# A change to a kernel

A Trainium2 kernel in raw Bass. Each change is traced through the code before it is run; then its result is given, and at the end why.

## The inputs

From the reference program:

~~~python
kernel_name = 'mk_gnn_ffn_d2_gnn_r8_4e29ac'
~~~

The reference program's inputs, by name, type and shape:

~~~text
x: float32 [1250, 512]
src: int32 [41250]
dst: int32 [41250]
edge_weight: float32 [41250]
L0_gnn_W: float32 [512, 512]
L0_ffn_ln1_g: float32 [512]
L0_ffn_ln1_b: float32 [512]
L0_ffn_wq: float32 [512, 512]
L0_ffn_wk: float32 [512, 512]
L0_ffn_wv: float32 [512, 512]
L0_ffn_wo: float32 [512, 512]
L0_ffn_ln2_g: float32 [512]
L0_ffn_ln2_b: float32 [512]
L0_ffn_wr: float32 [512, 64]
L0_ffn_w1: float32 [64, 512, 256]
L0_ffn_b1: float32 [64, 256]
L0_ffn_w2: float32 [64, 256, 512]
L0_ffn_b2: float32 [64, 512]
L1_gnn_W_l: float32 [512, 512]
L1_gnn_b_l: float32 [512]
L1_gnn_W_r: float32 [512, 512]
L1_gnn_gamma: float32 [512]
L1_gnn_beta: float32 [512]
L1_ffn_Wr: float32 [512, 8]
L1_ffn_W1: float32 [8, 512, 256]
L1_ffn_b1: float32 [8, 256]
L1_ffn_W2: float32 [8, 256, 512]
L1_ffn_b2: float32 [8, 512]
~~~

## The kernel

This version passes the check below. Parts that the changes do not touch are left out, as marked.

~~~python
from contextlib import ExitStack
import concourse.bass as bass
from concourse import mybir
F32 = mybir.dt.float32
BF16 = mybir.dt.bfloat16
I16 = mybir.dt.int16
U16 = mybir.dt.uint16
I32 = mybir.dt.int32
U32 = mybir.dt.uint32
ALU = mybir.AluOpType
ACT = mybir.ActivationFunctionType
AX = mybir.AxisListType
N = 1250
D = 512
P = 125
NT = N // P
KD = D // 128
# ... lines 18 to 26 left out
WINDOWS = -(-N // WD)
LAST_WINDOW = N - WD
# ... lines 29 to 31 left out
DH = D // NH
SCALE = DH ** -0.5
TOP = 2
E0, F0 = 64, 256
WS = 8
EARLY = 5
CAP = 2 * (N * TOP // E0)
E1, F1 = 8, 256
BR = 128
# ... lines 41 to 48 stand in the diff
    def __init__(self, engine, semaphore, at):
        self.engine, self.semaphore, self.at = engine, semaphore, at
    def __call__(self, instruction):
        self.at[0] += 1
        instruction.then_inc(self.semaphore, 1)
        self.engine.wait_ge(self.semaphore, self.at[0])
# ... lines 55 to 69 left out
def keep_busy(pe, T, bank, n):
    ones = T.ones_bf[:, 0:128]
    for _ in range(n):
        pe.matmul(T.ps[:, bank, :].rearrange("p (t e) -> p t e", t=4), ones, ones.unsqueeze(1).to_broadcast([P, 4, 128]),
                  start=True, stop=True)
def transpose_group(pe, T, rows, ready, S, use, g, first=0, banks=8):
# ... lines 76 to 78 left out
    for k in range(KD):
# ... lines 80 to 82 left out
        for t in range(t0, t0 + n):
            last = pe.transpose(T.ps[:, first + j % banks, (t - t0) * P:(t - t0 + 1) * P],
                                rows[:, t, k * 128:(k + 1) * 128], T.ident[:P, :P])
        last.then_inc(S.tiles_turned, 1)
def copy_group(act, T, out, S, use, g, first=0, banks=8):
# ... lines 88 to 98 left out
def row_moments(dve, link, T, rows, t, var_ready):
    link(dve.bn_stats(T.stats[:], rows[:, t, :]))
    link(dve.bn_aggr(T.moments[:, t, :], T.stats[:]))
    dve.tensor_scalar(T.spread[:, t:t + 1], T.moments[:, t, 1:2], EPS, None, ALU.add).then_inc(var_ready, 1)
# ... lines 103 to 106 left out
def normalize(dve, link, T, out, rows, t, gain=None, shift=None):
# ... lines 108 to 111 left out
    link(dve.scalar_tensor_tensor(out=out[:, t, :], in0=rows[:, t, :], scalar=T.moments[:, t, 0:1], in1=gain,
                                  op0=ALU.subtract, op1=ALU.mult))
# ... lines 114 to 125 left out
        link(dve.scalar_tensor_tensor(out=T.hi_f, in0=T.src_f, scalar=float(k * P), in1=T.hi_f,
                                      op0=ALU.is_ge, op1=ALU.add))
# ... lines 128 to 138 left out
    for a, columns in enumerate((T.lo_col, T.hi_col, T.dst_col, T.w_col)):
# ... lines 140 to 143 left out
    link(dve.scalar_tensor_tensor(out=T.hi_col, in0=T.hi_col, scalar=float(WD), in1=T.dst_col,
                                  op0=ALU.mult, op1=ALU.add))
    dve.sem_inc(S.columns_ready, 1)
def turn_edges(pe, T, S):
    pe.wait_ge(S.prep_done, 1)
    for a, rows in enumerate((T.lo_row, T.hi_f, T.dst_f, T.wgt)):
# ... lines 150 to 152 left out
    pe.transpose(T.ps[0:1, 5, NCH:NCH + NG], T.group_max, T.ident[:NG, :NG]).then_inc(S.prep_transposed, 1)
def graph_convolution(nc, T, S, A):
# ... lines 155 to 157 left out
    def visits(engine, name, body, before=None, after=None, peel=True):
# ... lines 159 to 185 left out
    with nc.Block() as block:
        @block.gpsimd
        def _(pool):
            pool.memset(T.ident[:], 0.0).then_inc(S.const_pool, 1)
# ... lines 190 to 233 left out
        def _(dve):
# ... lines 235 to 238 left out
            for i in range(PAIRS):
# ... lines 240 to 242 left out
                for t in (2 * i, 2 * i + 1):
                    dve.wait_ge(S.rows_std, t + 1)
                    normalize(dve, link, T, T.rows_a, T.x, t).then_inc(S.z_rows, 1)
# ... lines 246 to 250 left out
            def next_window():
                every = T.base_all.unsqueeze(2).to_broadcast([EC, NG, CJ])
                dve.tensor_tensor(T.rel_col, T.dst_col, every, ALU.subtract).then_inc(S.pass_step, 1)
                dve.tensor_scalar(T.base_now, T.base_all, float(LAST_WINDOW), -1.0, ALU.min, ALU.add).then_inc(S.pass_step, 1)
            def next_cells(done):
                dve.wait_ge(S.pass_step, done + 1)
                dve.scalar_tensor_tensor(out=T.rel_col, in0=T.rel_col, scalar=float(WD - 1), in1=T.rel_col,
                                         op0=ALU.subtract, op1=ALU.mult).then_inc(S.pass_step, 1)
# ... lines 259 to 262 left out
            def begin_pass(r):
# ... lines 264 to 266 left out
                dve.tensor_scalar(T.base_row[:], T.base_all[0:1, :], float(LAST_WINDOW), None, ALU.min).then_inc(S.pass_step, 1)
                dve.scalar_tensor_tensor(out=T.cell_col, in0=T.rel_col, scalar=0.0, in1=T.cell_any,
                                         op0=ALU.is_le, op1=ALU.mult).then_inc(S.pass_step, 1)
                dve.wait_ge(S.pass_step, r * STEPS + 6)
            starts = [dve.alloc_register(f"counts_start{b}") for b in range(2)]
            def add_counts(sums, seen, i):
                dve.wait_ge(S.ct_added, seen + (i + 2))
                dve.tensor_tensor(sums, sums, products(i % 2), ALU.add).then_inc(S.ct_added, 1)
# ... lines 275 to 290 left out
            def end_pass(seen):
# ... lines 292 to 298 left out
                dve.tensor_scalar(T.base_all, T.base_all, float(WD), None, ALU.add).then_inc(S.pass_step, 1)
# ... lines 300 to 310 left out
            def residual(t):
                dve.wait_ge(S.agg_done, t + 1)
                dve.scalar_tensor_tensor(out=T.x[:, t, :], in0=T.ps[:P, t % 2, :], scalar=0.0, in1=T.x[:, t, :],
                                         op0=ALU.max, op1=ALU.add).then_inc(S.agg_used, 1)
# ... lines 315 to 328 left out
        def _(act):
# ... lines 330 to 343 left out
            def product_row(t):
                act.wait_ge(S.z_done, t + 1)
                act.activation(T.rows_a[:, t, :], T.ps[:P, t % 2, :], ACT.Copy).then_inc(S.z_copied, 1)
# ... lines 347 to 366 left out
            def copy_weights(i, seen):
                act.wait_ge(S.products_done, seen + (i + 3))
                act.wait_ge(S.at_added, seen + (i + 1))
                act.activation(T.copied[:, i % 2, :], T.ps[:P, 2 + i % 2, 0:WC], ACT.Copy).then_inc(S.weights_copied, 1)
# ... lines 371 to 393 left out
        def _(pe):
            def turn(i):
                pe.wait_ge(S.z_rows, 2 * i + 2)
                for h in range(2):
                    if i > 0:
                        pe.wait_ge(S.tiles_copied, 2 * i + h - 1)
                    for k in (2 * h, 2 * h + 1):
                        for t in (2 * i, 2 * i + 1):
                            c0 = (2 * (k - 2 * h) + t - 2 * i) * P
# ... lines 403 to 474 left out
def choose(dve, link, T, experts, chosen, gap_ready):
# ... lines 476 to 488 left out
    dve.tensor_tensor(T.onehot[:, TOP, :, 0:experts], T.onehot[:, 0, :, 0:experts], T.onehot[:, 1, :, 0:experts],
                      ALU.add).then_inc(chosen, 1)
# ... lines 491 to 505 left out
def positions(dve, link, T, experts):
    for j in range(TOP):
        for b in range(2):
            last = dve.tensor_tensor(T.picked[:, 5 * b:5 * b + 5, 0:experts], T.onehot[:, j, 5 * b:5 * b + 5, 0:experts],
                                     T.ps[:P, 2 + b, 0:5 * experts].rearrange("p (t e) -> p t e", t=5), ALU.mult)
        link(last)
        link(dve.tensor_reduce(T.position[:, :, j], T.picked[:, :, 0:experts], AX.X, ALU.add))
def gate_rows(dve, link, T, experts, ready):
    dve.tensor_tensor(T.picked[:, :, 0:experts], T.onehot[:, 0, :, 0:experts],
                      T.gate[:, :, 0].unsqueeze(2).to_broadcast([P, NT, experts]), ALU.mult)
    link(dve.tensor_tensor(T.gate_rows[:, :, 0:experts], T.onehot[:, 1, :, 0:experts],
                           T.gate[:, :, 1].unsqueeze(2).to_broadcast([P, NT, experts]), ALU.mult))
    dve.tensor_tensor(T.gate_rows[:, :, 0:experts], T.gate_rows[:, :, 0:experts], T.picked[:, :, 0:experts], ALU.add)\
       .then_inc(ready, 1)
def place_in_rows(dve, T, rows, row, ready):
    dve.tensor_tensor(T.place_rows[:], T.row_iota[:, 0:rows].unsqueeze(1).to_broadcast([P, NT * TOP, rows]),
                      row[:].rearrange("p t j -> p (t j)").unsqueeze(2).to_broadcast([P, NT * TOP, rows]),
                      ALU.is_equal).then_inc(ready, 1)
def place_tiles(dve, T, place, columns):
    for j in range(TOP):
        last = dve.tensor_tensor(T.place_columns[:, j, :, 1, :], place[:, j, :, 0:columns],
                                 T.tile_iota[:].unsqueeze(2).to_broadcast([P, NT, columns]), ALU.mult)
    return last
def place_partitions(act, T, place, columns, ready):
    for j in range(TOP):
        act.activation(T.place_columns[:, j, :, 0, :], place[:, j, :, 0:columns], ACT.Copy, scale=T.part_number[:])\
           .then_inc(ready, 1)
def make_table(pe, T, bank, rows, columns):
    for t in range(NT):
        for j in range(TOP):
            last = pe.matmul(T.ps[:rows, bank, 0:2 * columns], T.place_rows[:, t * TOP + j, :],
# ... lines 537 to 539 left out
def make_choices(pe, T, bank, rows, place, columns):
    for t in range(NT):
        last = pe.matmul(T.ps[:rows, bank, 0:columns], T.place_rows[:, t * TOP + 1, :], place[:, 1, t, 0:columns],
                         start=(t == 0), stop=(t == NT - 1))
    return last
def token_ids(dve, link, T, bank, rows, columns):
# ... lines 546 to 556 stand in the diff
    sp.dma_start(T.ew2[slot], A.L0_ffn_w2[bass.ds(e, 1)].rearrange("o (k p) n -> p (o k) n", k=F0 // 128))\
      .then_inc(S.ew_loaded[slot], 16)
def gate_matrices(act, T, t, before, ready):
    if t >= 2:
        act.wait_ge(before, t - 1)
    for j in range(TOP):
        last = act.activation(T.diagonal[:, t % 2, j, :], T.ident[:P, :P], ACT.Copy, scale=T.gate[:, t, j:j + 1])
    last.then_inc(ready, 1)
def gated_sum(pe, T, t, bank, gates_t, biases, rows):
    pe.matmul(T.ps[:P, bank, :], gates_t[:, t * P:(t + 1) * P], biases, start=True, stop=False)
    for j in range(TOP):
        last = pe.matmul(T.ps[:P, bank, :], T.diagonal[:, t % 2, j, :], rows[j][:, t, :], start=False, stop=(j == TOP - 1))
    return last
def projections(nc, T, S, A):
    with nc.Block() as block:
        @block.sync
        def _(sp):
            sp.dma_start(T.w_v, A.L0_ffn_wv.rearrange("(k p) n -> p k n", k=KD)).then_inc(S.wv_loaded, 16)
            spare = NB - 4 * FOURS
# ... lines 576 to 582 stand in the diff
            for weights, loaded in ((T.w_b, S.wq_loaded), (T.w_a, S.wk_loaded)):
                if j > 0:
                    pe.wait_ge(S.partial_degrees, 1)
                    for c, (c0, n) in enumerate(CHUNKS):
                        last = pe.matmul(T.ps[:, 5 + c, 0:n], T.ones[:P, :], T.rdeg[:P, c0:c0 + n], start=True, stop=True)
                    last.then_inc(S.degrees_done, 1)
                pe.wait_ge(loaded, 16)
                for m in range(KD):
                    for c0, n in CHUNKS:
                        if j >= 5:
                            pe.wait_ge(S.proj_copied, j - 4)
                        for k in range(KD):
                            last = pe.matmul(T.ps[:, j % 5, 0:n], weights[:, k, m * 128:(m + 1) * 128],
                                             T.feats[:, k, c0:c0 + n], start=(k == 0), stop=(k == KD - 1))
# ... lines 597 to 599 left out
            for t in range(NT):
# ... lines 601 to 604 left out
                for k in range(KD):
                    last = pe.matmul(T.ps[:P, (j + t) % 5, :], T.feats[:, k, t * P:(t + 1) * P], T.w_v[:, k, :],
# ... lines 607 to 609 left out
        def _(dve):
            link = Chain(dve, S.dve_chain, T.dve_at)
            dve.tensor_reduce(T.rdeg[:P, :], T.ct.rearrange("p k n -> p n k"), AX.X, ALU.add).then_inc(S.partial_degrees, 1)
            dve.wait_ge(S.degrees_done, 1)
            for c, (c0, n) in enumerate(CHUNKS):
                last = dve.tensor_scalar(T.rdeg[:, c0:c0 + n], T.ps[:, 5 + c, 0:n], 1.0, None, ALU.max)
# ... lines 616 to 621 left out
        def _(act):
            j = 0
            for out in (T.qt, T.kt):
                for m in range(KD):
                    for c0, n in CHUNKS:
                        act.wait_ge(S.proj_done, j + 1)
                        act.activation(out[:, m, c0:c0 + n], T.ps[:, j % 5, 0:n], ACT.Copy).then_inc(S.proj_copied, 1)
                        j += 1
def attention(nc, T, S, A):
# ... lines 631 to 648 left out
    place_of = {u: i for i, u in enumerate(uses)}
    spare = [u for u in uses if u[0] not in IN_SCORES]
    spare_place = {u: i for i, u in enumerate(spare)}
    act_count = {u: i + 1 for i, u in enumerate(act_order)}
    dve_count = {u: i + 1 for i, u in enumerate(dve_order)}
# ... lines 654 to 662 left out
    def wait_filled(engine, use):
        engine.wait_ge(S.bank_filled, place_of[use] + 1)
    with nc.Block() as block:
# ... lines 666 to 676 stand in the diff
                m, t = steps[n]
                if n == 0:
                    pe.wait_ge(S.pads_ready, 2)
                else:
                    pe.wait_ge(S.exp_done, 2 * n)
                for c, (c0, width) in enumerate(CHUNKS):
                    if kept(n - 2):
                        wait_emptied(pe, ((1, 2, INVERSE)[c], n - 2))
                    for h in range(2):
                        b = DH * h
                        last = pe.matmul(T.ps[:P, 3 * h + c, 0:width], T.qt[b:b + DH, m, t * P:(t + 1) * P],
                                         T.kt[b:b + DH, m, c0:c0 + width], start=True, stop=True)
                        if c == len(CHUNKS) - 2 and h == 0 or c == len(CHUNKS) - 1:
                            last.then_inc(S.scores_done, 1)
            def turn(n, g):
                for i, (h, t) in enumerate(TURNS_OF[g]):
                    last = pe.transpose(T.ps[:P, bank_of((g, n)), i * P:(i + 1) * P],
                                        T.probs[2 * (n % 2) + h][:, t * P:(t + 1) * P], T.ident[:P, :P])
                last.then_inc(S.bank_filled, 1)
            def turns(n):
# ... lines 697 to 709 left out
                pe.transpose(T.ps[:, bank_of((INVERSE, n)), 0:P],
                             T.inverse_rows[:, n % 2, :], T.ident[:P, :P])\
# ... lines 712 to 732 left out
        def empty_turned(engine, copy, n, g, emptied):
            wait_filled(engine, (g, n))
            bank = T.ps[:P, bank_of((g, n)), 0:4 * P]
            if g == 2:
                copy(T.probs_t[:, n % 2, :, 8 * P:N], bank.rearrange("k (h c) -> k h c", h=2)).then_inc(emptied, 1)
            else:
                h, t = TURNS_OF[g][0]
                copy(T.probs_t[:, n % 2, h, t * P:(t + 4) * P], bank).then_inc(emptied, 1)
# ... lines 741 to 767 left out
        def _(dve):
            link = Chain(dve, S.dve_chain, T.dve_at)
            def first_maximum(n):
# ... lines 771 to 775 left out
                dve.tensor_scalar(T.neg_max[:, slot:slot + 1], T.last_max[:, n % 2:n % 2 + 1], T.row_max[:, slot:slot + 1],
                                  -SCALE, ALU.max, ALU.mult).then_inc(S.max_ready, 1)
# ... lines 778 to 790 left out
            def output(n):
# ... lines 792 to 794 left out
                dve.tensor_tensor(T.ot[:, m, t * P:(t + 1) * P], T.ps[:, bank_of((VALUES, n)), 0:P], T.inverse_t[:, n % 2, :],
                                  ALU.mult).then_inc(S.dve_emptied, 1)
# ... lines 797 to 809 left out
def first_router(nc, T, S, A):
    with nc.Block() as block:
        @block.tensor
        def _(pe):
# ... lines 814 to 846 left out
            make_table(pe, T, 7, CAP, E0).then_inc(S.table_made, 1)
            make_choices(pe, T, 1, CAP, T.onehot, E0).then_inc(S.table_made, 1)
# ... lines 849 to 853 left out
        def _(act):
# ... lines 855 to 859 left out
            for b in range(2):
                act.activation(T.logits[:, 5 * b:5 * b + 5, 0:E0],
                               T.ps[:P, 6 + b, 0:5 * E0].rearrange("p (t e) -> p t e", t=5), ACT.Copy).then_inc(S.logits_ready, 1)
# ... lines 863 to 867 left out
            for b in range(3):
                n = min(4, NT - 4 * b)
                act.activation(T.gates_t[:, 4 * b * P:(4 * b + n) * P], T.ps[:E0, 4 + b, 0:n * P], ACT.Copy)
        @block.vector
        def _(dve):
            link = Chain(dve, S.dve_chain, T.dve_at)
            def added(t):
                dve.wait_ge(S.wo_done, t + 1)
                dve.tensor_tensor(T.rows_b[:, t, :], T.ps[:P, t % 2, :], T.rows_b[:, t, :], ALU.add).then_inc(S.wo_used, 1)
                dve.wait_ge(S.wo_used, t + 1)
                row_moments(dve, link, T, T.rows_b, t, S.rows_var)
            def normalized(t):
                dve.wait_ge(S.rows_std, 1 * NT + t + 1)
                normalize(dve, link, T, T.rows_a, T.rows_b, t, T.affine[:, 2, :], T.affine[:, 3, :])\
# ... lines 882 to 896 left out
            place_in_rows(dve, T, CAP, T.position, S.placed)
            keep, row = T.keep, T.scratch
            link(dve.tensor_scalar(keep[:], T.position[:], float(CAP), None, ALU.is_lt))
            link(dve.tensor_tensor(T.gate[:], T.gate[:], keep[:], ALU.mult))
            link(dve.tensor_scalar(row[:], T.position[:], float(CAP - 1), None, ALU.min))
            link(dve.scalar_tensor_tensor(out=row[:], in0=T.expert[:], scalar=float(CAP), in1=row[:],
                                          op0=ALU.mult, op1=ALU.add))
            dve.tensor_copy(T.row_i[:], row[:])
# ... lines 905 to 912 stand in the diff
                sp.dma_start(T.affine[:, 2 + i, :], v.rearrange("(o d) -> o d", o=1).to_broadcast([P, D]))\
                  .then_inc(S.affine_loaded, 16)
            sp.dma_start(T.w_r, A.L0_ffn_wr.rearrange("(k p) e -> p k e", k=KD)).then_inc(S.wr_loaded, 16)
# ... lines 916 to 918 left out
            for p0, p1 in ((0, 120), (120, P)):
                sp.dma_start(A.rows0.rearrange("(t p) d -> p t d", t=NT)[p0:p1], T.rows_a[p0:p1]).then_inc(S.rows_stored, 16)
            sp.wait_ge(S.rows_stored, 32)
        @block.gpsimd
        def _(pool):
            for t in range(NT):
                pool.wait_ge(S.wo_used, t + 1)
                pool.tensor_tensor(T.x[:, t, :], T.x[:, t, :], T.rows_b[:, t, :], ALU.add)
# ... lines 927 to 929 left out
def gather_rows(pool, T, rows, slots, parts, loops, ids_ready, turned, loaded):
    def column(q, r):
        pool.tensor_copy(T.ex_ids[:parts, r % 4:r % 4 + 1], T.ids[:parts, bass.ds(q * 4 + r, 1)]).then_inc(ids_ready, 1)
    def gather(q, r, last=False):
# ... lines 934 to 937 left out
        pool.indirect_dma_start(slots[:parts, r % 2, :], None, rows,
                                bass.IndirectOffsetOnAxis(ap=T.ex_ids[:parts, r % 4:r % 4 + 1], axis=0),
                                bounds_check=N - 1, oob_is_err=False)\
# ... lines 941 to 949 left out
def first_experts(nc, T, S, A):
    FK = F0 // 128
    PEEL, SLOTS, LAG = 4, 4, 6
# ... lines 953 to 963 left out
    with nc.Block() as block:
        @block.sync
        def _(sp):
            sp.dma_start(T.eb1_rows, A.L0_ffn_b1).then_inc(S.columns_loaded, 16)
            for i, v in enumerate((A.L1_gnn_b_l, A.L1_gnn_gamma, A.L1_gnn_beta)):
                sp.dma_start(T.feature_rows[i * KD:(i + 1) * KD], v.rearrange("(m p) -> m p", m=KD)).then_inc(S.columns_loaded, 16)
            for slot in range(SLOTS):
# ... lines 971 to 977 left out
            sp.dma_start(T.w_a, A.L1_gnn_W_l.rearrange("(m p) n -> p m n", m=KD)).then_inc(S.wl_loaded, 16)
            sp.dma_start(T.w_b, A.L1_gnn_W_r.rearrange("(m p) n -> p m n", m=KD)).then_inc(S.wl_loaded, 16)
            sp.dma_start(T.b2_rows, A.L0_ffn_b2).then_inc(S.b2_loaded, 16)
# ... lines 981 to 991 stand in the diff
                if e >= SLOTS:
                    pool.wait_ge(S.ex_turned, e - SLOTS + 1)
                pool.indirect_dma_start(T.ex[:CAP, e % SLOTS, :], None, A.rows0,
                                        bass.IndirectOffsetOnAxis(ap=T.ids[:CAP, e:e + 1], axis=0),
                                        bounds_check=N - 1, oob_is_err=False).then_inc(S.ex_loaded[e % SLOTS], 16)
            def scatter(e):
# ... lines 998 to 1009 stand in the diff
        def _(pe):
            def turn(q, r):
                wait_count(pe, S.ex_loaded[r % SLOTS], q, 16 * WS // SLOTS, 16 * (r // SLOTS + 1))
                wait_count(pe, S.ex_turned_copied, q, WS, r - 1)
                for k in range(KD):
                    last = pe.transpose(T.ps[:, r % 2, k * CAP:(k + 1) * CAP], T.ex[:CAP, r % SLOTS, k * 128:(k + 1) * 128],
                                        T.ident[:CAP, :CAP])
                last.then_inc(S.ex_turned, 1)
            def hidden(q, r):
# ... lines 1019 to 1021 left out
                for f in range(FK):
                    for k in range(KD):
                        last = pe.matmul(T.ps[:, 2 + r % 2, f * CAP:(f + 1) * CAP],
# ... lines 1025 to 1027 left out
            def output(q, r):
                wait_count(pe, S.eh_ready, q, WS, r + 1)
                wait_count(pe, S.ey_copied, q, WS, r - 1)
                for f in range(FK):
                    last = pe.matmul(T.ps[:CAP, 4 + r % 2, :], T.eh[:, r % 2, f, :], T.ew2[r % WS][:, f, :],
                                     start=(f == 0), stop=(f == FK - 1))
# ... lines 1034 to 1036 left out
                if not is_last(q, r):
                    turn(q, r + 1)
                if not isinstance(q, int) or WS * q + r > 0:
                    output(q, r - 1)
# ... lines 1041 to 1047 stand in the diff
            output(LOOPS, (E0 - 1) - WS * LOOPS)
            banks = (6, 7, 0, 1, 2, 3, 4, 5)
            pe.wait_ge(S.wl_loaded, 32)
            pe.wait_ge(S.eh_ready, E0)
            for i, w in enumerate((T.w_a, T.w_b)):
                for k in range(KD):
                    bank = banks[KD * i + k]
                    if bank >= 4 and i > 0:
                        pe.wait_ge(S.ey_copied, E0)
                    for m in range(KD):
                        last = pe.transpose(T.ps[:, bank, m * 128:(m + 1) * 128], w[:, m, k * 128:(k + 1) * 128], T.ident[:])
# ... lines 1059 to 1063 left out
                    pe.wait_ge(S.bias_added, t - 1)
                pe.matmul(T.ps[:P, 6 + t % 2, :], T.gates_t[:, t * P:(t + 1) * P], T.b2_rows, start=True, stop=True)\
                  .then_inc(S.bias_done, 1)
        @block.scalar
# ... lines 1068 to 1074 stand in the diff
                wait_count(act, S.eh_done, q, WS, r + 1)
                wait_count(act, S.ey_done, q, WS, r - 1)
                for f in range(FK):
                    last = act.activation(T.eh[:, r % 2, f, :], T.ps[:, 2 + r % 2, f * CAP:(f + 1) * CAP],
                                          ACT.Gelu_apprx_tanh, bias=T.eb1[:, f, bass.ds(q * WS + r, 1)])
# ... lines 1080 to 1082 left out
            for i in range(2):
                for k in range(KD):
                    act.wait_ge(S.wl_turned, KD * i + k + 1)
                    act.activation(T.wl_t[:, i, k, :], T.ps[:, banks[KD * i + k], :], ACT.Copy).then_inc(S.wl_copied, 1)
        @block.vector
        def _(dve):
            def turned(q, r):
                wait_count(dve, S.ex_turned, q, WS, r + 1)
                wait_count(dve, S.eh_done, q, WS, r - 1)
                dve.tensor_copy(T.ex_t[:, r % 2], T.ps[:, r % 2, 0:KD * CAP].rearrange("p (k c) -> p k c", k=KD))\
                   .then_inc(S.ex_turned_copied, 1)
            def output(q, r):
                wait_count(dve, S.ey_done, q, WS, r + 1)
                wait_count(dve, S.ey_stored[r % SLOTS], q, 16 * WS // SLOTS, 16 * (r // SLOTS))
                dve.tensor_copy(T.ey[:CAP, r % SLOTS, :], T.ps[:CAP, 4 + r % 2, :]).then_inc(S.ey_copied, 1)
            def step(q, r):
                if not is_last(q, r):
# ... lines 1100 to 1105 stand in the diff
            for t in range(NT):
                dve.wait_ge(S.bias_done, t + 1)
                dve.tensor_tensor(T.x[:, t, :], T.ps[:P, 6 + t % 2, :], T.x[:, t, :], ALU.add).then_inc(S.bias_added, 1)
def second_convolution(nc, T, S, A):
    rows = (T.rows_a, T.rows_c)
    with nc.Block() as block:
        @block.tensor
        def _(pe):
            keep_busy(pe, T, 7, 12)
            for t in range(NT):
# ... lines 1116 to 1122 stand in the diff
                last.then_inc(S.moe_done, 1)
                for g in groups_after(t):
                    transpose_group(pe, T, T.rows_a, S.conv_rows, S, 2, g, 2, 6)
            pe.wait_ge(S.tiles_copied, turns_before(3))
            pe.wait_ge(S.ct_ready, NT)
            for m in range(KD):
                for c, (c0, n) in enumerate(CHUNKS):
# ... lines 1130 to 1132 left out
                    for k in range(NT):
                        last = pe.matmul(T.ps[:, j % 8, 0:n], T.rows_a[:, k, m * 128:(m + 1) * 128],
                                         T.ct_f[:, k, c0:c0 + n], start=(k == 0), stop=(k == NT - 1))
                    last.then_inc(S.sums_done, 1)
            for m in range(KD):
                for c, (c0, n) in enumerate(CHUNKS):
# ... lines 1139 to 1143 left out
                    for k in range(KD):
                        pe.matmul(T.ps[:, j % 8, 0:n], T.wl_t[:, 1, k, m * 128:(m + 1) * 128],
                                  T.feats[:, k, c0:c0 + n], start=(k == 0), stop=False)
                    if j == 0:
                        pe.wait_ge(S.means_ready, KD * 3)
                    for k in range(KD):
                        last = pe.matmul(T.ps[:, j % 8, 0:n], T.wl_t[:, 0, k, m * 128:(m + 1) * 128],
                                         T.means[:, k, c0:c0 + n], start=False, stop=(k == KD - 1))
# ... lines 1152 to 1155 left out
            for t in range(NT):
                if t >= 8:
                    pe.wait_ge(S.conv_added, t - 7)
                for m in range(KD):
                    last = pe.transpose(T.ps[:P, t % 8, m * 128:(m + 1) * 128], T.conv[:, m, t * P:(t + 1) * P], T.ident[:])
                last.then_inc(S.conv_turned, 1)
        @block.scalar
        def _(act):
            def counts(t):
                act.activation(T.ct_f[:, t], T.ct[:, t], ACT.Copy).then_inc(S.ct_ready, 1)
# ... lines 1166 to 1188 left out
        def _(dve):
            link = Chain(dve, S.dve_chain, T.dve_at)
            def add(t):
                dve.wait_ge(S.moe_done, t + 1)
                dve.tensor_tensor(T.x[:, t, :], T.ps[:P, t % 2, :], T.x[:, t, :], ALU.add).then_inc(S.moe_added, 1)
                dve.wait_ge(S.moe_added, t + 1)
                row_moments(dve, link, T, T.x, t, S.rows_var)
            def normalized(t):
                dve.wait_ge(S.rows_std, 2 * NT + t + 1)
                normalize(dve, link, T, T.rows_a, T.x, t).then_inc(S.conv_rows, 1)
# ... lines 1199 to 1209 left out
            for m in range(KD):
# ... lines 1211 to 1216 left out
                dve.tensor_scalar(T.bn_std[:, m:m + 1], T.bn_moments[:, m, 1:2], EPS, None, ALU.add).then_inc(S.bn_var, 1)
# ... lines 1218 to 1222 left out
            for t in range(NT):
                dve.wait_ge(S.conv_turned, t + 1)
                dve.tensor_tensor(T.x[:, t, :], T.ps[:P, t % 8, :], T.x[:, t, :], ALU.add).then_inc(S.conv_added, 1)
def second_router(nc, T, S, A):
    with nc.Block() as block:
# ... lines 1228 to 1240 left out
        def _(pe):
# ... lines 1242 to 1259 left out
            make_table(pe, T, 7, BR, NB).then_inc(S.table_made, 1)
# ... lines 1261 to 1283 left out
        def _(dve):
# ... lines 1285 to 1331 left out
            place_tiles(dve, T, T.place, NB).then_inc(S.placed, 1)
# ... lines 1333 to 1336 left out
            dve.wait_ge(S.table_made, 3)
            token_ids(dve, link, T, 7, BR, NB)
def second_experts(nc, T, S, A):
    FK = F1 // 128
# ... lines 1341 to 1354 left out
    with nc.Block() as block:
# ... lines 1356 to 1432 left out
        def _(dve):
# ... lines 1434 to 1437 left out
            def hidden(q, r):
# ... lines 1439 to 1441 left out
                dve.tensor_tensor(T.rh_sum[:, r % 2, :], T.ps[:, 2 + r % 2, 0:F1],
                                  T.b1_of[:, bass.ds(e, 1), :].rearrange("p o f -> p (o f)"), ALU.add).then_inc(S.rh_summed, 1)
# ... lines 1444 to 1457 left out
def finish(nc, T, S, A):
    rows = (T.rows_a, T.rows_d)
    with nc.Block() as block:
# ... lines 1461 to 1472 left out
        def _(pe):
            pe.wait_ge(S.b2_loaded, 32)
            for t in range(NT):
# ... lines 1476 to 1479 left out
                gated_sum(pe, T, t, t % 8, T.gates_t1, T.b2_rows1, rows).then_inc(S.moe1_done, 1)
        @block.vector
        def _(dve):
            for t in range(NT):
                dve.wait_ge(S.moe1_done, t + 1)
                dve.tensor_tensor(T.x[:, t, :], T.ps[:P, t % 8, :], T.x[:, t, :], ALU.add).then_inc(S.out_ready, 1)
        @block.sync
        def _(sp):
            for t in range(NT):
                sp.wait_ge(S.out_ready, t + 1)
                for p0, p1 in ((0, 120), (120, P)):
                    sp.dma_start(A.out[t * P + p0:t * P + p1], T.x[p0:p1, t, :]).then_inc(S.out_stored, 16)
            sp.wait_ge(S.out_stored, 32 * NT)
def semaphores_by_name(semaphores):
    S = Named()
    S.tiles_copied, S.tiles_turned = semaphores("tiles_copied tiles_turned")
    S.const_pool, S.edges_loaded, S.ident_ready = semaphores("const_pool edges_loaded ident_ready")
    S.x_loaded = semaphores(" ".join(f"x_loaded{i}" for i in range(NT // 2)))
    S.starts_ready, S.sums_cleared = semaphores("starts_ready sums_cleared")
    S.wq_loaded, S.affine_loaded = semaphores("wq_loaded affine_loaded")
    S.w0_loaded = semaphores(" ".join(f"w0_loaded{i}" for i in range(2)))
    S.prep_done, S.prep_transposed, S.columns_ready = semaphores("prep_done prep_transposed columns_ready")
    S.dve_chain, S.rows_var, S.rows_std = semaphores("dve_chain rows_var rows_std")
    S.z_rows, S.z_done, S.z_copied = semaphores("z_rows z_done z_copied")
    S.at_added, S.ct_added, S.pass_step = semaphores("at_added ct_added pass_step")
    S.counts_done, S.weighted_ready, S.sources_ready = semaphores("counts_done weighted_ready sources_ready")
    S.products_done, S.cells_ready, S.weights_copied = semaphores("products_done cells_ready weights_copied")
    S.ew_loaded = semaphores(" ".join(f"ew_loaded{i}" for i in range(WS)))
    S.wk_loaded, S.agg_used, S.agg_done = semaphores("wk_loaded agg_used agg_done")
    S.attn_rows, S.xf_var, S.xf_std = semaphores("attn_rows xf_var xf_std")
    S.wv_loaded, S.rows_filled, S.partial_degrees = semaphores("wv_loaded rows_filled partial_degrees")
    S.degrees_done, S.proj_copied, S.proj_done = semaphores("degrees_done proj_copied proj_done")
    S.wo_loaded, S.exp_done, S.scores_done = semaphores("wo_loaded exp_done scores_done")
    S.pads_ready, S.bank_filled, S.act_emptied = semaphores("pads_ready bank_filled act_emptied")
    S.dve_emptied, S.v_copied = semaphores("dve_emptied v_copied")
    S.v_done, S.max_ready, S.inverse_ready = semaphores("v_done max_ready inverse_ready")
    S.wr_loaded, S.wo_used, S.wo_done = semaphores("wr_loaded wo_used wo_done")
    S.x2_rows, S.logits_done, S.chosen = semaphores("x2_rows logits_done chosen")
    S.counted, S.placed, S.table_made = semaphores("counted placed table_made")
    S.gates_ready, S.gates_turned = semaphores("gates_ready gates_turned")
    S.logits_ready, S.gap_ready = semaphores("logits_ready gap_ready")
    S.gap_exp, S.rows_stored = semaphores("gap_exp rows_stored")
    S.columns_loaded, S.ey_done, S.wl_loaded = semaphores("columns_loaded ey_done wl_loaded")
    S.b2_loaded, S.ex_turned = semaphores("b2_loaded ex_turned")
    S.ex_turned_copied, S.eh_ready, S.eh_done = semaphores("ex_turned_copied eh_ready eh_done")
    S.ey_copied, S.columns_turned, S.eb1_ready = semaphores("ey_copied columns_turned eb1_ready")
    S.wl_turned, S.wl_copied, S.moe_added = semaphores("wl_turned wl_copied moe_added")
    S.diagonals_ready, S.moe_done, S.conv_rows = semaphores("diagonals_ready moe_done conv_rows")
    S.ct_ready, S.means_ready, S.sums_done = semaphores("ct_ready means_ready sums_done")
    S.conv_relu, S.conv_done, S.conv_normed = semaphores("conv_relu conv_done conv_normed")
    S.conv_added, S.conv_turned = semaphores("conv_added conv_turned")
    S.bn_var, S.bn_root = semaphores("bn_var bn_root")
    [S.bn_ready] = semaphores("bn_ready")
    S.ex_loaded = semaphores(" ".join(f"ex_loaded{i}" for i in range(4)))
    S.ey_stored = semaphores(" ".join(f"ey_stored{i}" for i in range(4)))
    S.bias_done, S.bias_added = semaphores("bias_done bias_added")
    S.y_gathered = semaphores(" ".join(f"y_gathered{i}" for i in range(NT // 2)))
    S.y1_gathered = semaphores(" ".join(f"y1_gathered{i}" for i in range(NT // 2)))
    [S.w12_loaded] = semaphores("w12_loaded")
    S.b11_loaded, S.f_rows = semaphores("b11_loaded f_rows")
    S.rx_ids_ready, S.rx_turned = semaphores("rx_ids_ready rx_turned")
    S.rx_copied, S.rh_summed, S.rh_done = semaphores("rx_copied rh_summed rh_done")
    S.rh_ready, S.rh_copied, S.rh_turned = semaphores("rh_ready rh_copied rh_turned")
    S.ry_copied, S.ry_done, S.ry_last = semaphores("ry_copied ry_done ry_last")
    S.moe1_done, S.diagonals1_ready, S.out_ready = semaphores("moe1_done diagonals1_ready out_ready")
    [S.out_stored] = semaphores("out_stored")
    [S.ones_bf_ready] = semaphores("ones_bf_ready")
    S.partitions_placed, S.blocks_placed = semaphores("partitions_placed blocks_placed")
    S.rx_loaded = semaphores(" ".join(f"rx_loaded{i}" for i in range(2)))
    S.ry_stored = semaphores(" ".join(f"ry_stored{i}" for i in range(2)))
    return S
def program(nc, A):
    with ExitStack() as stack:
        def sbuf(name, shape, dtype=F32):
            return stack.enter_context(nc.sbuf_tensor("b_" + name, shape, dtype))[:]
        def semaphores(names):
# ... lines 1556 to 1562 stand in the diff
        T.dve_at = [0]
        T.ps = stack.enter_context(nc.psum_tensor("ps", [128, 8, 512], F32))
        T.x = sbuf("x", [P, NT, D])
        T.ident = sbuf("ident", [128, 128])
        T.before = sbuf("before", [P, P], BF16)
        T.ones_bf = sbuf("ones_bf", [P, 128], BF16)
        T.ones = sbuf("ones", [128, 128])
        T.expert_iota = sbuf("expert_iota", [P, E0])
        T.block_iota = sbuf("block_iota", [BR, NB])
        T.row_starts = sbuf("row_starts", [BR, BLOCKS])
        T.part_number = sbuf("part_number", [P, 1])
        T.tile_iota = sbuf("tile_iota", [P, NT])
        T.ids_low = sbuf("ids_low", [128, E0])
        T.ids = sbuf("ids", [128, E0], I32)
        T.ex_ids = sbuf("ex_ids", [128, 4], I32)
        T.stats = sbuf("stats", [P, 6])
        T.moments = sbuf("moments", [P, NT, 2])
        T.spread, T.std, T.rstd, T.gap = (sbuf(n, [P, NT]) for n in ("spread", "std", "rstd", "gap"))
# ... lines 1581 to 1588 left out
        T.row_i = sbuf("row_i", [P, NT, TOP], I32)
# ... lines 1590 to 1599 left out
        T.loops = sbuf("loops", [1, 2], I32)
        T.block_expert = sbuf("block_expert", [BR, NB], I32)
        T.rdeg = sbuf("rdeg", [128, N])
        w_a, w_b = (sbuf(n, [128, KD, D]) for n in ("w_a", "w_b"))
        affine = sbuf("affine", [P, 4 * D])
        r1, r2, r5, r6 = (sbuf(n, [128, NT * D]) for n in ("r1", "r2", "r5", "r6"))
        AT_END = NT * N + 8
# ... lines 1607 to 1612 stand in the diff
        T.ct = r34[:P, AT_END:].bitcast(U16).rearrange("p (k n) -> p k n", k=NT)
        cut = Carve(r5)
        T.dst_i, T.src_i = (cut(NG, CJ * EC, I32).rearrange("p (j e) -> p j e", j=CJ) for _ in range(2))
        T.wgt, T.dst_f, T.src_f, T.hi_f, T.lo_row, T.cell_row = (
# ... lines 1617 to 1621 left out
        T.base_row, T.passes = cut(1, NG, I32), cut(1, 1, I32)
        T.base_all, T.base_now = cut(EC, NG), cut(EC, NG)
        cut = Carve(r6)
# ... lines 1625 to 1630 left out
        T.sources_bf = r6[:EC, 0:2 * CJ * P].bitcast(BF16).rearrange("e (b j s h) -> e b j s h", b=2, j=CJ, h=2)
        T.cells_bf = r6[:EC, 4 * CJ * P:4 * CJ * P + 2 * CJ * WC].bitcast(BF16)\
            .rearrange("e (b j c h) -> e b j c h", b=2, j=CJ, h=2)
        T.affine = affine[:].rearrange("p (a d) -> p a d", a=4)
        graph_convolution(nc, T, S, A)
        cut = Carve(r34[:, 0:AT_END])
        T.qt, T.kt = (cut(128, KD * N).rearrange("p (k n) -> p k n", k=KD) for _ in range(2))
        in_w_a = Carve(w_a.rearrange("p k d -> p (k d)"))
        T.probs = [cut(P, N + 1), cut(P, N + 1), in_w_a(P, N + 1), affine[:, 0:N + 1]]
        T.inverse_t = in_w_a(128, 2 * P).rearrange("p (b q) -> p b q", b=2)
        T.inverse_rows = in_w_a(P, 2 * 128).rearrange("p (b c) -> p b c", b=2)
        T.w_v = r6[:, 0:KD * D].rearrange("p (k d) -> p k d", k=KD)
        T.probs_t = r6[:P, 0:4 * N].rearrange("p (b h n) -> p b h n", b=2, h=2)
        T.v, T.ot = rows_of(r1), feats_of(r2)
        projections(nc, T, S, A)
        attention(nc, T, S, A)
        def table(cut, rows, columns):
            T.place_rows = cut(P, NT * TOP * rows, BF16).rearrange("p (c r) -> p c r", r=rows)
            T.place_columns = cut(P, TOP * NT * 2 * columns, BF16).rearrange("p (j t a c) -> p j t a c", j=TOP, t=NT, a=2)
        def router(cut, experts, rows):
            T.logits, T.picked = (cut(P, NT * experts).rearrange("p (t e) -> p t e", t=NT) for _ in range(2))
            T.onehot = cut(P, (TOP + 1) * NT * experts, BF16).rearrange("p (j t e) -> p j t e", j=TOP + 1, t=NT)
            T.gate_rows = rows(P, NT * 128).rearrange("p (t e) -> p t e", t=NT)
        slot = KD * F0 + F0 // 128 * D
        slots = [region[:, i * slot:(i + 1) * slot] for region, n in ((r34, EARLY), (r2, 2), (r6, WS - EARLY - 2))
                 for i in range(n)]
        T.ew1 = [s[:, 0:KD * F0].rearrange("p (k f) -> p k f", k=KD) for s in slots]
        T.ew2 = [s[:, KD * F0:].rearrange("p (k n) -> p k n", k=F0 // 128) for s in slots]
        cut = Carve(w_a.rearrange("p k d -> p (k d)"))
        T.w_r = cut(128, KD * E0).rearrange("p (k e) -> p k e", k=KD)
# ... lines 1661 to 1667 stand in the diff
        T.ex = cut(128, 4 * D).rearrange("p (s d) -> p s d", s=4)
        T.ex_t = cut(128, 2 * KD * CAP).rearrange("p (s k c) -> p s k c", s=2, k=KD)
        T.eh = cut(128, 2 * F0 // 128 * CAP).rearrange("p (s f c) -> p s f c", s=2, f=F0 // 128)
        T.ey = r6[:, slot:slot + 4 * D].rearrange("p (s d) -> p s d", s=4)
        T.eb1_rows = cut(E0, F0)
        T.feature_rows = cut(3 * KD, 128)
        T.eb1 = cut(128, F0 // 128 * E0).rearrange("p (f e) -> p f e", f=F0 // 128)
        T.wl_t = r5[:, 0:2 * KD * D].rearrange("p (i k d) -> p i k d", i=2, k=KD)
        first_experts(nc, T, S, A)
        T.ct_f = r34[:P, 0:NT * N].rearrange("p (k n) -> p k n", k=NT)
        T.diagonal = r5[:P, 2 * KD * D:2 * KD * D + 2 * TOP * P].rearrange("p (b j q) -> p b j q", b=2, j=TOP)
        T.feats = feats_of(r2)
        T.means, T.conv = feats_of(r6), feats_of(r1)
# ... lines 1681 to 1683 left out
        T.w2 = cut(128, E1 * F1 // 128 * D).rearrange("p (e k n) -> p e k n", e=E1, k=F1 // 128)
        router(cut, E1, cut)
        T.gates_t1, T.b2_rows1 = affine[:E1, 0:N], affine[:E1, N:N + D]
        T.b1 = r6[:, 0:E1 * F1]
        cut = Carve(r1)
        table(cut, BR, NB)
        T.place = cut(P, TOP * NT * NB, BF16).rearrange("p (j t b) -> p j t b", j=TOP, t=NT)
        cut = Carve(r6, E1 * F1)
# ... lines 1692 to 1696 left out
        cut = Carve(r1)
        T.rx = cut(128, 2 * D).rearrange("p (s d) -> p s d", s=2)
# ... lines 1699 to 1701 left out
        T.ry = cut(128, 2 * D).rearrange("p (s d) -> p s d", s=2)
# ... lines 1703 to 1729 left out
~~~

## The check

Each version is built for the chip and then run in the instruction-level simulator with its race detector on. The run must end, and the outputs must be finite and agree with the reference within bounds. A version can fail by a data race, a semaphore race, a deadlock, NaN or inf, wrong values, a read of memory that it has not written, or a refusal by the build. The simulator fills memory that was never written with NaN and refuses most reads of bytes that still belong to an earlier tile. The race detector takes semaphore waits and drains, with what follows from them, as order. Queue order serves between TensorE's matmuls and transposes, except in the row-tile case below; on another engine it does not order a compute instruction's write after an earlier compute instruction's read, whatever the distance. It also counts as data races, when nothing orders them, two engines on one PSUM bank and 32-partition quadrant, reads included; two matmuls from different row tiles of one tiling mode into one bank and quadrant; and two Pool instructions in which different Q7 cores both read or both write the same 16 partitions, the cores being counted from each operand's start partition. A wait on an engine's compute instruction covers its earlier compute instructions. Most reads of SBUF or PSUM bytes last written under another tensor's name are refused, padding included.

## Change 1, to the kernel above

~~~diff
--- before.py
+++ after.py
@@ -41,8 +41,10 @@
 NB = 4 * -(-((N * TOP + E1 * (BR - 1)) // BR) // 4)
 FOURS = -(-N * TOP // (4 * BR))
 BLOCKS = -(-N // BR)
-PART_SHIFT, TILE_SHIFT = 128, 32
+PART_SHIFT, TILE_SHIFT = 256, 32
 EMPTY = PART_SHIFT + TILE_SHIFT * P
+PLACES = NT * 128
+NOWHERE = PART_SHIFT * NT + TILE_SHIFT
 class Named:
     pass
 class Chain:
@@ -546,11 +548,12 @@
     link(dve.tensor_scalar(T.ids_low[:rows, 0:columns], T.ps[:rows, bank, 0:columns], float(EMPTY), None, ALU.add))
     dve.scalar_tensor_tensor(out=T.ids[:rows, 0:columns], in0=T.ps[:rows, bank, columns:2 * columns], scalar=float(P),
                              in1=T.ids_low[:rows, 0:columns], op0=ALU.mult, op1=ALU.add)
-    link(dve.scalar_tensor_tensor(out=T.ids_low[:rows, 0:columns], in0=T.ps[:rows, bank, columns:2 * columns],
-                                  scalar=float(P), in1=T.ids_low[:rows, 0:columns], op0=ALU.mult, op1=ALU.add))
-def choice_ids(dve, T, bank, rows, columns):
-    return dve.scalar_tensor_tensor(out=T.sids[:rows, 0:columns], in0=T.ps[:rows, bank, 0:columns],
-                                    scalar=float(N), in1=T.ids_low[:rows, 0:columns], op0=ALU.mult, op1=ALU.add)
+def choice_ids(dve, link, T, bank, choice_bank, rows, columns):
+    place, low = T.place_ids[:rows, 0:columns], T.ps[:rows, bank, 0:columns]
+    link(dve.tensor_scalar(place, low, float(NT), float(NOWHERE), ALU.mult, ALU.add))
+    link(dve.tensor_tensor(place, T.ps[:rows, bank, columns:2 * columns], place, ALU.add))
+    return dve.scalar_tensor_tensor(out=T.sids[:rows, 0:columns], in0=T.ps[:rows, choice_bank, 0:columns],
+                                    scalar=float(PLACES), in1=place, op0=ALU.mult, op1=ALU.add)
 def load_expert(sp, T, S, A, e, slot):
     sp.dma_start(T.ew1[slot], A.L0_ffn_w1[bass.ds(e, 1)].rearrange("o (k p) f -> p (o k) f", k=KD))\
       .then_inc(S.ew_loaded[slot], 16)
@@ -576,7 +579,11 @@
             sp.dma_start(A.y1[4 * FOURS:NB].rearrange("b r d -> r b d"),
                          T.feats.rearrange("p k n -> p (k n)")[:, 0:spare * D].rearrange("p (b d) -> p b d", b=spare))\
               .then_inc(S.rows_filled, 16)
-            sp.wait_ge(S.rows_filled, 16)
+            for j in range(TOP):
+                filled = A.y0[j * PLACES:(j + 1) * PLACES].rearrange("(p t) d -> p (t d)", t=NT)
+                for c0, c1 in ((0, KD * N), (KD * N, NT * D)):
+                    sp.dma_start(filled[:, c0:c1], T.feats.rearrange("p k n -> p (k n)")[:, 0:c1 - c0]).then_inc(S.rows_filled, 16)
+            sp.wait_ge(S.rows_filled, 80)
         @block.tensor
         def _(pe):
             j = 0
@@ -666,11 +673,6 @@
         @block.sync
         def _(sp):
             sp.dma_start(T.w_b, A.L0_ffn_wo.rearrange("(k p) n -> p k n", k=KD)).then_inc(S.wo_loaded, 16)
-            for j in range(TOP):
-                for p0, p1 in ((0, 120), (120, P)):
-                    sp.dma_start(A.y0[j * N:(j + 1) * N].rearrange("(t p) d -> p t d", t=NT)[p0:p1], T.x[p0:p1])\
-                      .then_inc(S.rows_filled, 16)
-            sp.wait_ge(S.rows_filled, 80)
         @block.tensor
         def _(pe):
             def scores(n):
@@ -905,8 +907,6 @@
             gate_rows(dve, link, T, E0, S.gates_ready)
             dve.wait_ge(S.table_made, 1)
             token_ids(dve, link, T, 7, CAP, E0)
-            dve.wait_ge(S.table_made, 2)
-            choice_ids(dve, T, 1, CAP, E0)
         @block.sync
         def _(sp):
             for i, v in enumerate((A.L0_ffn_ln2_g, A.L0_ffn_ln2_b)):
@@ -981,11 +981,10 @@
             for slot in range(SLOTS):
                 sp.wait_ge(S.ey_stored[slot], 16 * E0 // SLOTS)
             for i in range(NT // 2):
-                for p0, p1 in ((0, 120), (120, P)):
-                    for j, rows in enumerate((T.rows_a, T.rows_c)):
-                        sp.dma_start(rows[p0:p1, 2 * i:2 * i + 2],
-                                     A.y0[j * N:(j + 1) * N].rearrange("(t p) d -> p t d", t=NT)[p0:p1, 2 * i:2 * i + 2])\
-                          .then_inc(S.y_gathered[i], 16)
+                for j, rows in enumerate((T.all_a, T.all_c)):
+                    sp.dma_start(rows[:, 2 * i:2 * i + 2],
+                                 A.y0[j * PLACES:(j + 1) * PLACES].rearrange("(p t) d -> p t d", t=NT)[:, 2 * i:2 * i + 2])\
+                      .then_inc(S.y_gathered[i], 16)
         @block.gpsimd
         def _(pool):
             def gather(e):
@@ -998,12 +997,10 @@
                 pool.wait_ge(S.ey_copied, e + 1)
                 pool.indirect_dma_start(A.y0, bass.IndirectOffsetOnAxis(ap=T.sids[:CAP, e:e + 1], axis=0),
                                         T.ey[:CAP, e % SLOTS, :], None,
-                                        bounds_check=TOP * N - 1, oob_is_err=False).then_inc(S.ey_stored[e % SLOTS], 16)
+                                        bounds_check=TOP * PLACES - 1, oob_is_err=False).then_inc(S.ey_stored[e % SLOTS], 16)
             for e in range(E0 + LAG):
                 if e < E0:
                     gather(e)
-                if e == LAG:
-                    pool.wait_ge(S.rows_filled, 80)
                 if e >= LAG:
                     scatter(e - LAG)
         @block.tensor
@@ -1041,7 +1038,7 @@
             keep_busy(pe, T, 5, 16)
             pe.wait_ge(S.columns_loaded, 64)
             for f in range(FK):
-                pe.transpose(T.ps[:, 7, f * E0:(f + 1) * E0], T.eb1_rows[:, f * 128:(f + 1) * 128], T.ident[:E0, :E0])
+                pe.transpose(T.ps[:, 4, f * E0:(f + 1) * E0], T.eb1_rows[:, f * 128:(f + 1) * 128], T.ident[:E0, :E0])
             pe.transpose(T.ps[:, 6, 0:3 * KD], T.feature_rows, T.ident[:3 * KD, :3 * KD]).then_inc(S.columns_turned, 1)
             turn(0, 0)
             experts(pe, step)
@@ -1068,7 +1065,7 @@
         def _(act):
             act.wait_ge(S.columns_turned, 1)
             act.activation(T.feature[:], T.ps[:, 6, 0:3 * KD].rearrange("p (i m) -> p i m", m=KD), ACT.Copy)
-            act.activation(T.eb1, T.ps[:, 7, 0:FK * E0].rearrange("p (f e) -> p f e", f=FK), ACT.Copy).then_inc(S.eb1_ready, 1)
+            act.activation(T.eb1, T.ps[:, 4, 0:FK * E0].rearrange("p (f e) -> p f e", f=FK), ACT.Copy).then_inc(S.eb1_ready, 1)
             act.preload_act_table(ACT.Gelu_apprx_tanh)
             act.wait_ge(S.eb1_ready, 1)
             def step(q, r):
@@ -1100,6 +1097,8 @@
                     turned(q, r + 1)
                 if not isinstance(q, int) or WS * q + r > 0:
                     output(q, r - 1)
+            link = Chain(dve, S.dve_chain, T.dve_at)
+            link(choice_ids(dve, link, T, 7, 1, CAP, E0))
             turned(0, 0)
             experts(dve, step)
             output(LOOPS, (E0 - 1) - WS * LOOPS)
@@ -1116,7 +1115,7 @@
                 if t >= 2:
                     pe.wait_ge(S.moe_added, t - 1)
                 pe.wait_ge(S.diagonals_ready, t + 1)
-                pe.wait_ge(S.y_gathered[t // 2], 64)
+                pe.wait_ge(S.y_gathered[t // 2], 32)
                 for j in range(TOP):
                     last = pe.matmul(T.ps[:P, t % 2, :], T.diagonal[:, t % 2, j, :], rows[j][:, t, :],
                                      start=(j == 0), stop=(j == TOP - 1))
@@ -1556,7 +1555,7 @@
             return [stack.enter_context(nc.semaphore(name)) for name in names.split()]
         S = semaphores_by_name(semaphores)
         A.rows0 = nc.dram_tensor("rows0", [N, D], F32).ap()
-        A.y0 = nc.dram_tensor("y0", [TOP * N, D], F32).ap()
+        A.y0 = nc.dram_tensor("y0", [TOP * PLACES, D], F32).ap()
         A.rows1 = nc.dram_tensor("rows1", [N, D], F32).ap()
         A.y1 = nc.dram_tensor("y1", [NB, BR, D], F32).ap()
         T = Named()
@@ -1607,6 +1606,7 @@
         r34 = sbuf("r34", [128, AT_END + NT * N // 2])
         T.w_a, T.w_b = w_a, w_b
         T.rows_a, T.rows_b, T.rows_c, T.rows_d = (rows_of(r) for r in (r1, r5, r6, r2))
+        T.all_a, T.all_c, T.all_d = (r[:].rearrange("p (t d) -> p t d", t=NT) for r in (r1, r6, r2))
         T.feats = feats_of(r2)
         T.at = r34[:P, 0:NT * N].rearrange("p (k n) -> p k n", k=NT)
         T.ct_words = r34[:P, NT * N:]
@@ -1661,7 +1661,7 @@
         router(Carve(r34[:, 0:NT * N], EARLY * slot), E0, cut)
         table(Carve(r6), CAP, E0)
         T.gates_t, T.b2_rows = affine[:E0, 0:N], affine[:E0, N:N + D]
-        T.sids = affine[:CAP, N + D:N + D + E0].bitcast(I32)
+        T.sids, T.place_ids = affine[:CAP, N + D:N + D + E0].bitcast(I32), affine[:CAP, N + D + E0:N + D + 2 * E0]
         T.feats = feats_of(r6)
         first_router(nc, T, S, A)
         cut = Carve(r1)
~~~

### Trace

1. Hunks in order:
 - PART_SHIFT goes 128 to 256, so EMPTY = 256 + 32·125 = 4256; PLACES = 1280 and NOWHERE = 2592 are new.
 - `token_ids` loses its second, linked op; `choice_ids` is rewritten with `T.place_ids`, banks 7 and 1.
 - `projections` sp fills y0 from `T.feats`, `rows_filled` to 80.
 - `attention` sp loses its y0 fills and their wait.
 - `first_router` dve loses the wait `table_made` 2 and `choice_ids`.
 - `first_experts`: sp reads y0 into 128-partition views; Pool gets a new bounds_check and loses the `rows_filled` wait; eb1 moves from bank 7 to bank 4; dve runs `choice_ids` first.
 - `second_convolution` waits `y_gathered` 32.
 - y0 has 2560 rows; `all_a/all_c/all_d` and `place_ids` are new.

2. Arithmetic of token ids. The shifts imply table entries p−256 and t−32; the lines that set `part_number` and `tile_iota` are left out. A used row gives p−256+4256+125(t−32) = p+125t. An empty row gives 4256, above N−1 = 1249. `place_columns` is BF16: the values −256..−132 are integers of magnitude at most 256, so eight significant bits hold them exactly.

3. Arithmetic of places. 10(p−256)+2592+(t−32) = 10p+t. The last token, p=124 and t=9, gives 1249; choice 1 adds 1280, so 2529. An empty row gives 2592, above the bound 2559, and is skipped. The old shift would have left an empty row inside the bound, so a larger one is needed. Layout `(p t) d` with t=10 puts row 10p+t on partition p, tile t: it agrees with the reading DMA.

4. Operand legality in `choice_ids`. `tensor_scalar` reads bank 7; `tensor_tensor` reads bank 7 and SBUF `place`; the last reads bank 1 and `place`. The Trainium skill's PSUM page allows VectorE one tensor input from PSUM, and each op has one. Same-engine read-after-write on VectorE needs a wait or an explicit drain, and the VectorE page warns of stale reads; both intermediate results are linked. All start at partition 0, CAP = 78 rows. Output to int32 from fp32 exact integers.

5. Storage of `place_ids`: affine columns 1826..1889 of 2048. `sids` ends at 1825, `b2_rows` at 1761, `gates_t` at 1249. These columns were ln2 beta, read by `normalize` in the preceding block. No live data is hit.

6. Do banks 7 and 1 survive until `first_experts`? In `first_router`, `make_table` fills bank 7 columns 0..127 and `make_choices` bank 1 columns 0..63; PE lines 849 to 853 are left out. The printed consumer of what follows, act's gates copy, reads banks 4, 5 and 6. Nothing printed rewrites 7 or 1. Removing the `table_made` 2 wait leaves the block boundary as order, which also carries act's unsignalled `gates_t` copy to the PE. The count still reaches 3 in the second router.

7. Does PE overwrite bank 1 while dve reads it? `turn(0,0)` uses bank 0. `turn(0,1)` writes bank 1 and its own wait on `ex_turned_copied` is r−1 = 0, which is no wait. A race suspicion stands unless something earlier on PE waits. `hidden` of expert 0 reads `ex_t[0]`, produced by `turned(0,0)`, which dve issues after `link(choice_ids(...))` has waited. The head of PE `step` is left out (three lines: room for the `ey_done` increment, the def and `hidden(q, r)`), and step goes on to `turn(q, r+1)` and `output(q, r-1)`, so `hidden(q, r)` fits only ahead of them. Any right `hidden(0,0)` must wait for `ex_turned_copied` 1, so bank 1 is written after the read. This rests on that hidden order.

8. Bank 7 in `first_experts`: eb1 no longer lands there. The next writer is the `wl` transposes, behind `pe.wait_ge(S.eh_ready, E0)`, long after `choice_ids`. That is safe.

9. Bank 4: transposes of eb1 write columns 0..127; act copies them and then does `act.wait_ge(S.eb1_ready, 1)` before any Gelu. PE `output(0,0)` writes bank 4 behind `eh_ready` 1, incremented by a later act instruction. `keep_busy` uses bank 5, which nobody reads then. Feature rows stay in bank 6. dve's first reads, banks 7 and 1, meet act on 6 and 4 and PE on 4, 5, 6 and 0: no shared bank.

10. `sids` reader: Pool `scatter(0)` follows `pool.wait_ge(S.ey_copied, e + 1)`; that increment comes from dve after the chained `choice_ids`. `ids` come from `first_router`. The last write to `ids` in `token_ids` is now unlinked, yet it ends the dve program in both routers; formerly `choice_ids` ended the first one unlinked too, and Pool read `sids` in the next block.

11. y0 fill: `T.feats` is r2, 128 × 5000. Columns 0..4999 and 5000..5119 (120 elements from 0) make 5120 = 10·512 per partition. Two halves × two DMAs × 16 + 16 = 80, matching `sp.wait_ge(S.rows_filled, 80)`. The whole 2560 rows are written, finite. r2 is only read in this block; `T.ot` writes it in attention, after sp's wait and the block end. Dropping the Pool wait is covered by the same wait, several blocks earlier. Rows dropped for capacity keep finite fill and have gate zero.

12. Reading back: per i two DMAs × 16 = 32, agreeing with the PE wait 32. sp first waits 16·64/4 = 256 on each `ey_stored`, so every scatter has landed. The DMAs now also cover partitions 125..127 of r1 and r6. Live there were `ex_t`, `eh` and `eb1` (r1) and expert slot 7 (r6). All 64 scatters imply `ey_copied` 64, hence all PE outputs, hence all Gelu and hidden reads. Rows 1250..1279 were filled, so no unwritten DRAM is read.

13. After that, `means` and `conv` reuse r6 and r1 on all 128 partitions. They follow sums that follow PE's `y_gathered` waits for all five pairs, and the semaphore covers the whole DMA. `normalize` into `rows_a` tile t follows `moe_done`, which follows the wait of that pair.

14. `dve_chain`: `T.dve_at` is shared and the new links lie outside the expert loop, so three increments match three waits. `all_d` is unused.

15. Weighing: no fault follows from the printed lines. The riskiest new access is dve's read of bank 1 against `turn(0,1)`; `dve` linking `choice_ids` before `turned(0,0)`, together with hidden's need of `ex_t[0]`, closes it. The forecast is a pass, with residual doubt in omitted lines 849 to 853 and 1019 to 1036.

Verdict before the run: it passes the check (chance of passing: 85 in 100).

### Result

The version passed the check.

## Why change 1 passed

A near version produced NaN or inf:

~~~text
NonfiniteError: y0 has 3072 nan elements, 2.34375%
~~~

From that version to this one:

~~~diff
--- before.py
+++ after.py
@@ -580,5 +580,9 @@
                          T.feats.rearrange("p k n -> p (k n)")[:, 0:spare * D].rearrange("p (b d) -> p b d", b=spare))\
               .then_inc(S.rows_filled, 16)
-            sp.wait_ge(S.rows_filled, 16)
+            for j in range(TOP):
+                filled = A.y0[j * PLACES:(j + 1) * PLACES].rearrange("(p t) d -> p (t d)", t=NT)
+                for c0, c1 in ((0, KD * N), (KD * N, NT * D)):
+                    sp.dma_start(filled[:, c0:c1], T.feats.rearrange("p k n -> p (k n)")[:, 0:c1 - c0]).then_inc(S.rows_filled, 16)
+            sp.wait_ge(S.rows_filled, 80)
         @block.tensor
         def _(pe):
@@ -670,9 +674,4 @@
         def _(sp):
             sp.dma_start(T.w_b, A.L0_ffn_wo.rearrange("(k p) n -> p k n", k=KD)).then_inc(S.wo_loaded, 16)
-            for j in range(TOP):
-                for p0, p1 in ((0, 120), (120, P)):
-                    sp.dma_start(A.y0[j * PLACES:(j + 1) * PLACES].rearrange("(p t) d -> p t d", t=NT)[p0:p1], T.x[p0:p1])\
-                      .then_inc(S.rows_filled, 16)
-            sp.wait_ge(S.rows_filled, 80)
         @block.tensor
         def _(pe):
@@ -1003,6 +1002,4 @@
                 if e < E0:
                     gather(e)
-                if e == LAG:
-                    pool.wait_ge(S.rows_filled, 80)
                 if e >= LAG:
                     scatter(e - LAG)
@@ -1042,5 +1039,5 @@
             pe.wait_ge(S.columns_loaded, 64)
             for f in range(FK):
-                pe.transpose(T.ps[:, 7, f * E0:(f + 1) * E0], T.eb1_rows[:, f * 128:(f + 1) * 128], T.ident[:E0, :E0])
+                pe.transpose(T.ps[:, 4, f * E0:(f + 1) * E0], T.eb1_rows[:, f * 128:(f + 1) * 128], T.ident[:E0, :E0])
             pe.transpose(T.ps[:, 6, 0:3 * KD], T.feature_rows, T.ident[:3 * KD, :3 * KD]).then_inc(S.columns_turned, 1)
             turn(0, 0)
@@ -1069,5 +1066,5 @@
             act.wait_ge(S.columns_turned, 1)
             act.activation(T.feature[:], T.ps[:, 6, 0:3 * KD].rearrange("p (i m) -> p i m", m=KD), ACT.Copy)
-            act.activation(T.eb1, T.ps[:, 7, 0:FK * E0].rearrange("p (f e) -> p f e", f=FK), ACT.Copy).then_inc(S.eb1_ready, 1)
+            act.activation(T.eb1, T.ps[:, 4, 0:FK * E0].rearrange("p (f e) -> p f e", f=FK), ACT.Copy).then_inc(S.eb1_ready, 1)
             act.preload_act_table(ACT.Gelu_apprx_tanh)
             act.wait_ge(S.eb1_ready, 1)
@@ -1101,4 +1098,6 @@
                 if not isinstance(q, int) or WS * q + r > 0:
                     output(q, r - 1)
+            link = Chain(dve, S.dve_chain, T.dve_at)
+            link(choice_ids(dve, link, T, 7, 1, CAP, E0))
             turned(0, 0)
             experts(dve, step)
~~~

The place that could most easily have broken is the part of `A.y0` that no token owns. Its new layout has PLACES = 1280 rows per choice, 10p+t on 128 partitions, but only 125 partitions hold tokens, so rows 1250 to 1279 of each choice are never scattered. The `first_experts` DMA nevertheless reads every partition: `rows[:, 2 * i:2 * i + 2]`, 128·2·512 = 131072 elements for one pair of tiles and one choice.

The near version filled `A.y0` from `T.x[p0:p1]`, which ends at P = 125. Three partitions stayed unwritten: 3·2·512 = 3072 elements, which is 3/128 = 2.34375%, exactly the message. That the finding is on this read is likely, because the count fits one such transfer; the message names only `y0`.

The present version fills from `T.feats` on all 128 partitions, in column ranges 0 to 4999 and 5000 to 5119. Together they cover 5120 = 10·512, and `sp.wait_ge(S.rows_filled, 80)` counts 16 + 4·16. The rule, that never-written memory is NaN, comes from the check.

Moving the fill out of `attention` also moves its wait. The printed lines of the near version show no call of `choice_ids`; its message does not show what that did.

On a chip. No chip run of this version is shown, and a pass in the simulator leaves that open.

The trace in hindsight. The forecast was right. Steps 11 and 12 decided it: the whole 2560 rows are filled, and "Rows 1250..1279 were filled, so no unwritten DRAM is read", which is exactly the near version's fault. Step 15 ranked bank 1 as the riskiest access instead; the only near run shown failed on the fill.

Step 1 is false in "loses its second, linked op": `token_ids` had three ops, the second is unlinked and stays, and the third was removed. The other counts hold on recounting: 4256, 2592, 2529, 80, 256 and 32.

Step 6 rested on the left-out tail of the PE program in `first_router`, and step 7 on the unseen waits of `hidden`. The pass settles both for the simulator only.

To carry over. When a DRAM buffer is padded to 128 partitions and read back whole, check that its fill covers the padding rows too, since a fill from a 125-partition tile leaves them unwritten.
